# A change to a kernel

A Trainium2 kernel in raw Bass. Each change is traced through the code before it is run; then its result is given, and at the end why.

## The kernel

This version passes the check below. Parts that the changes do not touch are left out, as marked.

~~~python
from contextlib import ExitStack
import concourse.bass as bass
from concourse import mybir
from concourse.alu_op_type import AluOpType as ALU
F32 = mybir.dt.float32
F32R = mybir.dt.float32r
BF16 = mybir.dt.bfloat16
I32 = mybir.dt.int32
ACT = mybir.ActivationFunctionType
AXIS = mybir.AxisListType
P = 128
BATCH, S, D = 32, 256, 256
F, E, R = 1024, 8, 16
STAGES = 6
ER = E * R
SC = S // P
DC = D // P
FC = F // P
TILE = 512
KT = TILE // P
TILES = BATCH * S // TILE
# ... lines 22 to 24 left out
RING = 4
S_RING = 3
GROUP = 4
GCOLS = GROUP * SC
RSQRT_SEED = float(0x5F3759DF)
def adaln_moe_ffn(nc, x, side, itok, embed, norm_w, w1, w3, w2, gate_w, a1, b1, a3, b3, a2, b2, out):
    ctx = ExitStack()
    with ctx:
        def sem(name):
            return ctx.enter_context(nc.semaphore(name))
# ... lines 35 to 38 left out
        bank = [ctx.enter_context(nc.psum_tensor(f"bank{k}", [P, 512], F32)) for k in range(8)]
        t_scratch = nc.dram_tensor("t_scratch", [BATCH * P, DC * S], F32, kind="Internal").ap()
        hot_scratch = nc.dram_tensor("hot_scratch", [2, E, COLS, P], BF16, kind="Internal").ap()
        scale_scratch = nc.dram_tensor("scale_scratch", [2, COLS, P], F32, kind="Internal").ap()
        sb(ctx, "pad_w", [P, 352])
        ident = sb(ctx, "ident", [P, P])
# ... lines 45 to 49 left out
        a2T = split("a2T", [P, FC, ER])
# ... lines 51 to 56 left out
        gateT = sb(ctx, "gateT", [P, DC, E])
# ... lines 58 to 76 left out
        gate_in = sb(ctx, "gate_in", [E, D])
# ... lines 78 to 97 left out
        kv = [sb(early, f"kv{k}", [P, SC, D]) for k in range(RING)]
# ... lines 99 to 106 left out
        embed_in = sb(early, "embed_in", [STAGES, S])
        itok_in = sb(early, "itok_in", [STAGES, BATCH], I32)
# ... lines 109 to 115 left out
        mask1 = [sb(late, f"mask1_{k}", [ER, TILE], BF16) for k in range(2)]
        mask_d = [sb(late, f"mask_d{k}", [ER, TILE], BF16) for k in range(2)]
# ... lines 118 to 126 left out
        act_br = [sb(late, f"act_br{k}", [P, TILE]) for k in range(2)]
# ... lines 128 to 130 left out
        br_hi = [sb(late, f"br_hi{k}", [P, TILE], F32R) for k in range(2)]
        br_lo = [sb(late, f"br_lo{k}", [P, TILE], F32R) for k in range(2)]
        z_a = sb(late, "z_a", [ER, TILE])
        z_b = sb(late, "z_b", [ER, TILE])
        z_hi = sb(late, "z_hi", [ER, TILE], F32R)
        z_lo = sb(late, "z_lo", [ER, TILE], F32R)
        y_scaled = sb(late, "y_scaled", [P, KT // 2, D])
# ... lines 138 to 144 stand in the diff
        w1_rest_loaded = sem("w1_rest_loaded")
        w3_loaded = sem("w3_loaded")
# ... lines 147 to 151 left out
        gate_wT_ready = sem("gate_wT_ready")
        gate_w_copied = sem("gate_w_copied")
# ... lines 154 to 160 left out
        kv_loaded = sems("kv_loaded", RING)
# ... lines 162 to 211 left out
        s_hi_ready = sem("s_hi_ready")
        br_hi_ready = sem("br_hi_ready")
        down_in_ready = sem("down_in_ready")
        z_done = sem("z_done")
# ... lines 216 to 221 stand in the diff
        z_hi_ready = sem("z_hi_ready")
        z_lo_ready = sem("z_lo_ready")
# ... lines 224 to 229 left out
        def f32(ap):
            return ap.bitcast(F32)
        jobs = []
        def nw_at(c):
            return nw[:, c:c + 1]
        a13_in = (a1_in, a3_in)
        jobs.append(([(128 * (2 * c + w), 128, a13_in[w][:, c * P:(c + 1) * P], ER)
                      for c in range(DC) for w in range(2)],
                     [(256 * c, 256, a13T[0][:, c].rearrange("p w e -> p (w e)"),
                       a13T[1][:, c].rearrange("p w e -> p (w e)"), nw_at(c)) for c in range(DC)]))
        for src, dst in ((w1_in, w1T), (w3_in, w3T)):
            for c in range(DC):
                for j0 in range(0, FC, 4):
                    jobs.append(([(128 * k, 128, src[:, j0 + k, c * P:(c + 1) * P], P) for k in range(4)],
# ... lines 244 to 252 left out
        for src, dst in ((b1_by_j, b1T), (b3_by_j, b3T)):
            for j0 in range(0, FC, 4):
                jobs.append(([(128 * k, 128, src[:, j0 + k].rearrange("p e r -> p (e r)"), P) for k in range(4)],
# ... lines 256 to 258 left out
        for j0 in range(0, FC, 4):
            jobs.append(([(128 * k, 128, a2_in[:, j0 + k:F:FC], ER) for k in range(4)],
                         [(0, 512, a2T[0][:, j0:j0 + 4].rearrange("p j e -> p (j e)"),
                           a2T[1][:, j0:j0 + 4].rearrange("p j e -> p (j e)"), 1.0)]))
# ... lines 263 to 266 left out
        JOBS_PER_STEP = 2
        HEAD_JOBS = 1
# ... lines 269 to 275 stand in the diff
            first = HEAD_JOBS + JOBS_PER_STEP * c
# ... lines 277 to 282 stand in the diff
        TILE_STEPS = range(ROWS_STEP + 1, ROWS_STEP + 7)
        T0_STEPS = range(27, 29)
# ... lines 285 to 291 left out
        def chunk_no(c, j=0):
            return FC * c + j
        def s_at(c, j):
            k = chunk_no(c, j) % S_RING
            return s_hi[k], s_lo[k]
# ... lines 297 to 301 left out
        y_bank, sa_bank, ba_bank = (bank[4], bank[5]), bank[6], bank[7]
        @block.sync
        def _(sp):
# ... lines 305 to 308 left out
            def load_xs(c):
                if c >= RING:
                    sp.wait_ge(q_ready, c - RING + 1)
                sp.dma_start(x_in[c % RING][:, :, :], x_rows[bass.ds(SC * c, SC)].rearrange("k p d -> p k d")
                             ).then_inc(xs_loaded[c % RING], 16)
            def load_kv(c):
                if c >= RING:
                    sp.wait_ge(value_lo_ready, c - RING + 1)
                sp.dma_start(kv[c % RING][:, :, :], side_rows[bass.ds(SC * c, SC)].rearrange("k p d -> p k d")
                             ).then_inc(kv_loaded[c % RING], 16)
            def store(c):
                sp.wait_ge(oT_copied, c + 1)
                sp.dma_start(t_scratch[bass.ds(P * c, P), :].rearrange("p (n s) -> p n s", s=P).rearrange(
                             "p (d h) s -> p d h s", d=DC), oT[c % 2][:, :, :, 0:P]
                             ).then_inc(t_stored[c % 2], 16)
            def store_rows(r):
                sp.wait_ge(rows_copied, r + 1)
                cols = bass.ds(GCOLS * r, GCOLS)
                sp.dma_start(hot_scratch[:, :, cols].rearrange("w e c n -> (w e) c n"), hot_rows[:, :]
                             ).then_inc(rows_stored, 16)
                sp.dma_start(scale_scratch[:, cols], scale_rows[:, :]).then_inc(rows_stored, 16)
            def step(c):
                if c + 3 < BATCH:
                    load_kv(c + 3)
# ... lines 333 to 343 stand in the diff
            load_xs(2)
            sp.dma_start(w1_in[:, :, P:2 * P], w1_cols[:, :, P:2 * P]).then_inc(w1_rest_loaded, 16)
            load_kv(2)
            sp.dma_start(w3_in[:, :, :], w3.rearrange("(p j) d -> p j d", j=FC)).then_inc(w3_loaded, 16)
            load_xs(3)
            load_kv(3)
            sp.dma_start(w2_in[:, :, :], w2.rearrange("(c p) f -> p c f", p=P)).then_inc(w2_loaded, 16)
            sp.dma_start(b1_in[:, :, :], b1.rearrange("e (p j) r -> p e (j r)", j=FC)).then_inc(b_loaded, 16)
            sp.dma_start(b3_in[:, :, :], b3.rearrange("e (p j) r -> p e (j r)", j=FC)).then_inc(b_loaded, 16)
            load_xs(4)
            sp.dma_start(a2_in[:, :], a2.rearrange("e r f -> (e r) f")).then_inc(a2_loaded, 16)
            for c in range(DC):
                sp.dma_start(b2_in[:, c], b2[:, c * P:(c + 1) * P, :].rearrange("e p r -> p e r")
# ... lines 357 to 359 left out
            def load_t(c):
                par = c % 2
                sp.dma_start(t_in[par][:, :, :, :].rearrange("p b c s -> p b (c s)"),
                             t_seqs[bass.ds(2 * c, 2)].rearrange("b p n -> p b n")
                             ).then_inc(tile_loaded[par], 16)
            def load_masks(c):
                par, cols = c % 2, bass.ds(KT * c, KT)
                for w, dst in enumerate((mask1, mask_d)):
                    rows = hot_scratch[w, :, cols].rearrange("e k n -> e (k n)").unsqueeze(1)
                    sp.dma_start(dst[par][:, :], rows.to_broadcast([E, R, TILE])).then_inc(tile_loaded[par], 16)
            def load_scales(c):
                par, cols = c % 2, bass.ds(KT * c, KT)
                for w, dst in enumerate((rho, rstd)):
                    row = scale_scratch[w, cols].rearrange("k n -> (k n)")
                    sp.dma_start(dst[par][:, :], row.partition_broadcast(P)).then_inc(tile_loaded[par], 16)
            def load_tile(c):
                sp.wait_ge(z_lo_ready, c - 1)
                sp.wait_ge(t_lo_ready, c - 1)
                load_t(c)
                sp.wait_ge(rows_stored, 32 * (c // 2 + 1))
                load_masks(c)
                load_scales(c)
            def load_tile_part(k):
                c = k // 3
                if k == 0:
                    sp.wait_ge(wT_ready, JOBS)
                    for p in range(2):
                        sp.wait_ge(t_stored[p], 32)
                    load_t(c)
                    store_rows(0)
                if k == 1:
                    sp.wait_ge(rows_stored, 32)
# ... lines 392 to 404 left out
            def store_out(c):
                half = KT // 2
                for ready, k in ((out_a_ready, 0), (out_b_ready, half)):
                    sp.wait_ge(ready, c + 1)
                    sp.dma_start(out_rows[bass.ds(KT * c + k, half)].rearrange("k p d -> p k d"),
                                 x_out[c % 2][:, k:k + half, :]).then_inc(out_stored[c % 2], 16)
            def last_store_out(c):
                for k in range(KT):
                    sp.wait_ge(out_block_ready, k + 1)
                    sp.dma_start(out_rows[KT * c + k], x_out[c % 2][:, k, :]).then_inc(out_stored[c % 2], 16)
            def stored(c):
                sp.wait_ge(out_stored[c % 2], 32 * (c // 2 + 1))
# ... lines 417 to 421 left out
            for k in range(2):
                sp.wait_ge(t_stored[k], 16 * BATCH // 2)
            sp.wait_ge(gate_ready, BATCH)
# ... lines 425 to 439 left out
            sp.wait_ge(out_stored[(TILES - 1) % 2], 32 * (TILES // 2 - 1) + 16 * KT)
        @block.gpsimd
        def _(pool):
            nc.gpsimd.memset(ident[:, :], 0.0).then_inc(const_ready, 1)
# ... lines 444 to 450 left out
            def value_low(c):
                pool.wait_ge(value_hi_ready, c + 1)
                hi, lo = value[c % 2]
# ... lines 454 to 463 left out
            def place_gate(k):
                pool.wait_ge(gate_w_copied, 1)
# ... lines 466 to 483 left out
            for c in range(BATCH):
# ... lines 485 to 487 left out
                if c in B_STEPS:
                    src, dst = ((b1_in, b1_by_j), (b3_in, b3_by_j))[c - B_STEPS[0]]
                    pool.wait_ge(b_loaded, 16 * B_LOADS)
# ... lines 491 to 493 left out
            def v_low(c, k):
                pool.wait_ge(v_hi_ready, v_count(c, k))
                nc.gpsimd.tensor_tensor(v_lo[k][:, :], v_full[k][:, :], f32(v_hi[k][:, :]),
                                        ALU.subtract).then_inc(v_lo_ready, 1)
# ... lines 498 to 514 left out
            add_residual(TILES - 2)
        @block.scalar
        def _(act):
# ... lines 518 to 524 stand in the diff
                nc.scalar.activation(qT[c % 2][0][:, :], qT_bank[:, :], ACT.Copy).then_inc(qT_hi_ready, 1)
                nc.scalar.activation(kT[c % 2][0][:, :], kT_bank[:, :], ACT.Copy).then_inc(kT_hi_ready, 1)
            def first_qk_high():
                act.wait_ge(kT_ready, 1)
                nc.scalar.activation(kT[0][0][:, :], kT_bank[:, :], ACT.Copy).then_inc(kT_hi_ready, 1)
                act.wait_ge(qkT_ready, 1)
                nc.scalar.activation(qT[0][0][:, :], qT_bank[:, :], ACT.Copy).then_inc(qT_hi_ready, 1)
            def value_high(c):
                act.wait_ge(kv_loaded[c % RING], 16 * (c // RING + 1))
                nc.scalar.activation(value[c % 2][0][:, :, :], kv[c % RING][:, :, :], ACT.Copy
                                     ).then_inc(value_hi_ready, 1)
            def exp(c):
                act.wait_ge(max_ready, c + 1)
                for h in range(SC):
                    last = nc.scalar.activation(prob[c % 2][:, h, :], score_bank[:, h * S:(h + 1) * S], ACT.Exp,
                                                bias=neg_max[c % 2][:, h:h + 1],
                                                accum_out=row_sum[:, SC * c + h:SC * c + h + 1])
                last.then_inc(prob_ready, 1)
            def probT_high(c):
                act.wait_ge(probT_ready, c + 1)
                nc.scalar.activation(probT[c % 2][0][:, :], probT_bank[:, :], ACT.Copy).then_inc(probT_hi_ready, 1)
            def copy_oT(c):
# ... lines 547 to 549 left out
                nc.scalar.activation(oT[c % 2][:, :, :, 0:P].rearrange("p d h s -> p (d h) s"),
                                     o_bank[:, :].rearrange("p (n s) -> p n s", s=P), ACT.Copy).then_inc(oT_copied, 1)
# ... lines 552 to 554 left out
            def copy_rows(r, src, first=False):
                act.wait_ge(rows_ready, r + 1)
                if not first:
# ... lines 558 to 570 stand in the diff
                if jobs_here and c == 0:
# ... lines 572 to 588 stand in the diff
                step(c, c in JOB_STEPS)
                if c == ROUTE_STEP + 7:
                    exp_gap(0)
            def t_high(c):
                act.wait_ge(t_scaled_ready, c + 1)
                nc.scalar.activation(of_tile(t_hi[c % 2][:, :, :]), by_half(t_in[c % 2][:, :, :, :]), ACT.Copy
                                     ).then_inc(t_hi_ready, 1)
            def v_high(c, k):
                act.wait_ge(v_ready, v_count(c, k))
                nc.scalar.activation(v_hi[k][:, :], v_full[k][:, :], ACT.Copy).then_inc(v_hi_ready, 1)
            def first_silu(c, j):
                act.wait_ge(h1_first, chunk_no(c, j) + 1)
                nc.scalar.activation(silu_a[j % 2][:, :], h1_bank[j % 2][:, :], ACT.Silu).then_inc(silu_a_ready, 1)
            def second_silu(c, j):
                act.wait_ge(h1_second, chunk_no(c, j) + 1)
                nc.scalar.activation(silu_b[:, :], h1_bank[j % 2][:, :], ACT.Silu).then_inc(silu_b_ready, 1)
            def down_high(c, j):
                n = chunk_no(c, j)
                if n >= 2:
                    act.wait_ge(z_done, n - 1)
                act.wait_ge(act_br_ready, n + 1)
                nc.scalar.activation(br_hi[j % 2][:, :], act_br[j % 2][:, :], ACT.Copy).then_inc(br_hi_ready, 1)
# ... lines 611 to 613 left out
                nc.scalar.activation(s_at(c, j)[0][:, :], act_s[j % 2][:, :], ACT.Copy).then_inc(s_hi_ready, 1)
            def z_high(c):
                act.wait_ge(z_ready, c + 1)
                nc.scalar.activation(z_hi[:, :], z_a[:, :], ACT.Copy).then_inc(z_hi_ready, 1)
            def last_z_high(c):
                for h in range(2):
                    act.wait_ge(z_ready, c + h + 1)
                    cols = slice(h * TILE // 2, (h + 1) * TILE // 2)
                    nc.scalar.activation(z_hi[:, cols], z_a[:, cols], ACT.Copy).then_inc(z_hi_ready, 1)
# ... lines 623 to 629 left out
            def act_tile(c, first=False, last=False, routes=False):
# ... lines 631 to 634 left out
                else:
                    second_silu(c - 1, FC - 1)
                    act.wait_ge(h3_second, chunk_no(c))
# ... lines 638 to 642 left out
                for j in range(1, FC):
# ... lines 644 to 647 left out
                    if j == FC - 1 and last:
                        act.wait_ge(act_b_ready, chunk_no(c, j))
# ... lines 650 to 659 left out
            def first_t_high(dc):
                act.wait_ge(t_scaled_ready, 1)
                last = nc.scalar.activation(t_hi[0][:, dc].rearrange("p (b s) -> p b s", b=2), t_in[0][:, :, dc],
                                            ACT.Copy)
# ... lines 664 to 670 left out
            end = TILES - 1
            for c in range(TILES):
                act_tile(c, first=c == 0, last=c == end, routes=c in ROUTE_TILES)
            down_high(end, FC - 1)
            last_z_high(end)
# ... lines 676 to 682 stand in the diff
            nc.vector.tensor_scalar(stage_hot[:, :], itok_f[:, :], stage_id[:, 0:1], None, ALU.is_equal
                                    ).then_inc(stage_ready, 1)
            dve.wait_ge(bias_ready, 1)
            nc.vector.tensor_copy(bias[:, :, :].rearrange("p h b -> p (h b)"), bias_bank[:, 0:SC * BATCH]
                                  ).then_inc(bias_copied, 1)
            dve.wait_ge(bias_copied, 1)
# ... lines 689 to 695 stand in the diff
                if c >= 2:
                    dve.wait_ge(qkT_ready, c - 1)
# ... lines 698 to 703 left out
            def qk_low(c):
                dve.wait_ge(qT_hi_ready, c + 1)
                nc.vector.tensor_tensor(qT[c % 2][1][:, :], qT_bank[:, :], f32(qT[c % 2][0][:, :]), ALU.subtract)
                dve.wait_ge(kT_hi_ready, c + 1)
                nc.vector.tensor_tensor(kT[c % 2][1][:, :], kT_bank[:, :], f32(kT[c % 2][0][:, :]), ALU.subtract
                                        ).then_inc(qkT_lo_ready, 1)
            def first_qk_low():
                dve.wait_ge(kT_hi_ready, 1)
                nc.vector.tensor_tensor(kT[0][1][:, :], kT_bank[:, :], f32(kT[0][0][:, :]), ALU.subtract
                                        ).then_inc(kT_lo_ready, 1)
                dve.wait_ge(qT_hi_ready, 1)
                nc.vector.tensor_tensor(qT[0][1][:, :], qT_bank[:, :], f32(qT[0][0][:, :]), ALU.subtract
                                        ).then_inc(qkT_lo_ready, 1)
            def row_max(c):
                dve.wait_ge(scores_ready, c + 1)
                nc.vector.tensor_reduce(neg_max[c % 2][:, :], score_bank[:, :].rearrange("p (h t) -> p h t", h=SC),
                                        AXIS.X, ALU.max, negate=True).then_inc(max_ready, 1)
            def probT_low(c):
                dve.wait_ge(probT_hi_ready, c + 1)
                nc.vector.tensor_tensor(probT[c % 2][1][:, :], probT_bank[:, :], f32(probT[c % 2][0][:, :]),
                                        ALU.subtract).then_inc(probT_lo_ready, 1)
            def keep_gate(c):
                dve.wait_ge(gate_ready, c + 1)
                cols = bass.ds(SC * c, SC)
# ... lines 728 to 747 left out
            def route_copy(r):
                cols = bass.ds(GCOLS * r, GCOLS)
# ... lines 750 to 791 left out
            def route_gap(r):
                link(r, 27, nc.vector.tensor_tensor(g_t[:, :], g_top2[:, :], g_top1[:, :], ALU.subtract))
                nc.vector.tensor_tensor(g_t[:, :], g_t[:, :], scales[:, 1], ALU.mult).then_inc(gap_ready, 1)
# ... lines 795 to 808 left out
            def load_weight(c, buffer_used=True):
# ... lines 810 to 812 left out
                nc.vector.tensor_scalar(rt[c % 2][:, :], w_first[:, bass.ds(KT * c, KT)], 1.0, None,
                                        ALU.mult).then_inc(rt_ready, 1)
            def beside(c):
# ... lines 816 to 837 left out
                    scale_t(0, 0)
                if c == T0_STEPS[1]:
# ... lines 840 to 846 stand in the diff
                    weight_low(jobs_of(c)[0])
                if c >= 2:
                    keep_gate(c - 2)
# ... lines 850 to 855 stand in the diff
                    weight_low(jobs_of(c)[1])
                beside(c)
# ... lines 858 to 862 left out
            def mask_u(c, first=False):
# ... lines 864 to 868 left out
                for k in v_order(c):
                    u = (h1_bank[0], h3_bank[0])[k % 2]
                    m = (mask1, mask_d)[k // 2][c % 2]
                    nc.vector.tensor_tensor(v_full[k][:, :], u[:, :], m[:, :], ALU.mult).then_inc(v_ready, 1)
            def first_act(c, j):
                dve.wait_ge(h3_first, chunk_no(c, j) + 1)
                dve.wait_ge(silu_a_ready, chunk_no(c, j) + 1)
                nc.vector.tensor_tensor(act_a[j % 2][:, :], silu_a[j % 2][:, :], h3_bank[j % 2][:, :], ALU.mult
                                        ).then_inc(act_a_ready, 1)
            def second_act(c, j):
                n = chunk_no(c, j)
                dve.wait_ge(h3_second, n + 1)
                dve.wait_ge(silu_b_ready, n + 1)
                nc.vector.tensor_tensor(act_b[:, :], silu_b[:, :], h3_bank[j % 2][:, :], ALU.mult
                                        ).then_inc(act_b_ready, 1)
                dve.wait_ge(act_b_ready, n + 1)
                nc.vector.tensor_tensor(act_br[j % 2][:, :], act_b[:, :], rho[c % 2][:, :], ALU.mult
                                        ).then_inc(act_br_ready, 1)
                dve.wait_ge(act_br_ready, n + 1)
# ... lines 888 to 911 stand in the diff
                    nc.vector.tensor_tensor(z_lo[:, cols], z_a[:, cols], f32(z_hi[:, cols]), ALU.subtract
                                            ).then_inc(z_lo_ready, 1)
            def mask_z(c):
                n = c + 1
                dve.wait_ge(z_done, chunk_no(c, FC))
                nc.vector.tensor_tensor(z_b[:, :], ba_bank[:, :], mask_d[c % 2][:, :], ALU.mult).then_inc(z_b_ready, 1)
                nc.vector.tensor_tensor(z_a[:, :], sa_bank[:, :], mask1[c % 2][:, :], ALU.mult).then_inc(z_a_ready, 1)
                dve.wait_ge(z_b_ready, n)
                dve.wait_ge(z_a_ready, n)
                nc.vector.tensor_tensor(z_a[:, :], z_a[:, :], z_b[:, :], ALU.add).then_inc(z_ready, 1)
                dve.wait_ge(z_hi_ready, n)
                nc.vector.tensor_tensor(z_lo[:, :], z_a[:, :], f32(z_hi[:, :]), ALU.subtract).then_inc(z_lo_ready, 1)
            def add_residual(c, half, ready):
                dve.wait_ge(y_ready, 2 * c + half + 1)
                dve.wait_ge(x_loaded[c % 2], 16 * (c // 2 + 1))
                for h in range(KT // 2):
                    k = half * KT // 2 + h
                    last = nc.vector.scalar_tensor_tensor(x_out[c % 2][:, k, :], y_bank[half][:, h * D:(h + 1) * D],
                                                          rt[c % 2][:, k:k + 1], x_out[c % 2][:, k, :],
                                                          ALU.mult, ALU.add)
                last.then_inc(ready, 1)
            def last_add_residual(c):
                dve.wait_ge(x_loaded[c % 2], 16 * (c // 2 + 1))
                for k in range(KT):
                    dve.wait_ge(y_ready, 2 * c + k // 2 + 1)
                    nc.vector.scalar_tensor_tensor(x_out[c % 2][:, k, :], y_bank[k // 2][:, k % 2 * D:(k % 2 + 1) * D],
                                                   rt[c % 2][:, k:k + 1], x_out[c % 2][:, k, :],
                                                   ALU.mult, ALU.add).then_inc(out_block_ready, 1)
            def dve_tile(c, first=False, last=False, routes=False):
# ... lines 941 to 947 left out
                for j in range(1, FC):
# ... lines 949 to 961 left out
                    down_low(c, j - 1)
# ... lines 963 to 975 left out
                step(c, c in JOB_STEPS)
            end = TILES - 1
# ... lines 978 to 984 stand in the diff
        def _(pe):
            def product(dst, w, x_parts, start, stop, grouped=True):
                (w_hi, w_lo), (x_hi, x_lo) = w, x_parts
                nc.tensor.matmul(dst, w_hi, x_hi, start=start, stop=False, skip_group_check=not grouped)
                nc.tensor.matmul(dst, w_hi, x_lo, start=False, stop=False, skip_group_check=not grouped)
                return nc.tensor.matmul(dst, w_lo, x_hi, start=False, stop=stop, skip_group_check=not grouped)
            def at(parts, *index):
                return parts[0][index], parts[1][index]
            ALL = slice(None)
            def keep_clock(n):
# ... lines 995 to 1003 stand in the diff
                                        stage_hot[:, :], start=True, stop=True)
            last.then_inc(bias_ready, 1)
            def weight_job(n):
                if n == A13_JOB:
                    pe.wait_ge(a13_loaded, 16 * A13_LOADS)
# ... lines 1009 to 1018 left out
                    pe.wait_ge(w2_loaded, 16)
                if n == A2_JOB:
# ... lines 1021 to 1030 stand in the diff
                    for h in range(SC):
                        last = nc.tensor.transpose(dst[:, dc * S + h * P:dc * S + (h + 1) * P],
                                                   src[:, h, dc * P:(dc + 1) * P], ident[:, :])
                return last
            def transpose_qk(c):
                pe.wait_ge(q_ready, c + 1)
                transpose_seq(q[c % 2], qT_bank)
                pe.wait_ge(kv_loaded[c % RING], 16 * (c // RING + 1))
                transpose_seq(kv[c % RING], kT_bank).then_inc(qkT_ready, 1)
            def first_transpose_qk():
                pe.wait_ge(kv_loaded[0], 16)
                transpose_seq(kv[0], kT_bank).then_inc(kT_ready, 1)
                for h, ready in enumerate((q_half_ready, q_ready)):
                    pe.wait_ge(ready, 1)
                    for dc in range(DC):
                        last = nc.tensor.transpose(qT_bank[:, dc * S + h * P:dc * S + (h + 1) * P],
                                                   q[0][:, h, dc * P:(dc + 1) * P], ident[:, :])
# ... lines 1048 to 1080 left out
            def attend(c):
                pe.wait_ge(value_lo_ready, c + 1)
                pe.wait_ge(probT_lo_ready, c + 1)
                for dc in range(DC):
                    for tc in range(SC):
                        last = product(o_bank[:, dc * S:(dc + 1) * S],
                                       at(value[c % 2], ALL, tc, slice(dc * P, (dc + 1) * P)),
                                       at(probT[c % 2], ALL, slice(tc * S, (tc + 1) * S)), tc == 0, tc == SC - 1)
                last.then_inc(o_ready, 1)
            def gate(c, first=False):
# ... lines 1091 to 1095 left out
                for h in range(SC):
                    for dc in range(DC):
                        last = nc.tensor.matmul(gate_bank[:, h * GATE_STRIDE:(h + 1) * GATE_STRIDE],
                                                oT[c % 2][:, dc, h, 0:P], oT[c % 2][:, dc, h, 0:GATE.stop],
                                                start=(dc == 0), stop=(dc == DC - 1))
                last.then_inc(gate_ready, 1)
            def transpose_rows(r, dst):
                pe.wait_ge(rho_ready, r + 1)
# ... lines 1104 to 1109 stand in the diff
                else:
                    scores(c)
                if c + 1 < BATCH:
                    transpose_qk(c + 1)
                if jobs_here:
# ... lines 1115 to 1120 stand in the diff
                    pe.wait_ge(gate_w_copied, 1)
                if c >= 1:
                    attend(c - 1)
                transpose_prob(c)
# ... lines 1125 to 1135 stand in the diff
                step(c, c in JOB_STEPS)
            pe.wait_ge(w_lo_ready, JOBS)
# ... lines 1138 to 1140 left out
            def low_rank(c):
                pe.wait_ge(t_lo_ready, c + 1)
                for w, dst in ((0, h1_bank[0]), (1, h3_bank[0])):
                    for dc in range(DC):
                        last = product(dst[:, :], at(a13T, ALL, dc, w), (t_hi[c % 2][:, dc], t_lo[c % 2][:, dc]),
                                       dc == 0, dc == DC - 1)
                last.then_inc(u_ready, 1)
            def first_expert(c, j):
                f = slice(j * P, (j + 1) * P)
                for wT, bT, dst, k, done in ((w1T, b1T, h1_bank[j % 2], 0, h1_first),
# ... lines 1151 to 1153 left out
                    for dc in range(DC):
                        product(dst[:, :], at(wT, ALL, dc, f), (t_hi[c % 2][:, dc], t_lo[c % 2][:, dc]), dc == 0, False)
                    if j == 0:
                        pe.wait_ge(v_lo_ready, v_count(c, k))
                    product(dst[:, :], at(bT, ALL, f), (v_hi[k][:, :], v_lo[k][:, :]), False, True).then_inc(done, 1)
            def second_expert(c, j):
                if j == 0:
                    pe.wait_ge(v_lo_ready, 4 * c + 4)
                pe.wait_ge(act_a_ready, chunk_no(c, j) + 1)
                f = slice(j * P, (j + 1) * P)
                for bT, dst, k, done in ((b1T, h1_bank[j % 2], 2, h1_second), (b3T, h3_bank[j % 2], 3, h3_second)):
                    product(dst[:, :], at(bT, ALL, f), (v_hi[k][:, :], v_lo[k][:, :]), False, True, grouped=False
# ... lines 1166 to 1168 left out
            def down_y(c, j):
                pe.wait_ge(down_in_ready, chunk_no(c, j) + 1)
                for k in range(KT):
# ... lines 1172 to 1182 stand in the diff
                pe.wait_ge(z_lo_ready, c + 1)
                for k in range(KT):
                    if last_tile and k == KT // 2:
                        pe.wait_ge(z_lo_ready, c + 2)
                    last = product(y_block(k), at((z_hi, z_lo), ALL, slice(k * P, (k + 1) * P)),
                                   at(b2T, ALL, ALL), False, True, grouped=False)
# ... lines 1189 to 1193 left out
            def pe_tile(c, first=False, last=False, routes=False, routed=False):
                n = chunk_no(c)
# ... lines 1196 to 1203 left out
                else:
                    second_expert(c - 1, FC - 1)
                    down_z(c - 1, FC - 2).then_inc(z_done, 1)
                first_expert(c, 0)
                for j in range(1, FC):
                    if not (first and j == 1):
# ... lines 1210 to 1215 stand in the diff
                        gate(BATCH - 1)
                    if j == FC - 1 and last:
# ... lines 1218 to 1225 stand in the diff
                    if j == 3 and not first:
                        wait_y_read(c - 1)
                    if j >= 2:
                        down_z(c, j - 2).then_inc(z_done, 1)
# ... lines 1230 to 1232 left out
                    if j % 2 == 1 and j > 1:
                        down_y(c, j - 3)
                        down_y(c, j - 2)
# ... lines 1236 to 1244 stand in the diff
        'L0_ffn_w2', 'L0_ffn_gate_w', 'L0_ffn_a1', 'L0_ffn_b1', 'L0_ffn_a3', 'L0_ffn_b3', 'L0_ffn_a2', 'L0_ffn_b2']
def kernel(**inputs):
# ... lines 1247 to 1259 left out
~~~

## The check

Each version is built for the chip and then run in the instruction-level simulator with its race detector on. The run must end, and the outputs must be finite and agree with the reference within bounds. A version can fail by a data race, a semaphore race, a deadlock, NaN or inf, wrong values, a read of memory that it has not written, or a refusal by the build. The simulator fills memory that was never written with NaN and refuses most reads of bytes that still belong to an earlier tile.

## Change 1, to the kernel above

~~~diff
--- before.py
+++ after.py
@@ -138,7 +138,8 @@
         x_out = [sb(late, f"x_out{k}", [P, KT, D]) for k in range(2)]
         warm_ready = sem("warm_ready")
         const_ready = sem("const_ready")
-        stage_loaded = sem("stage_loaded")
+        itok_loaded = sem("itok_loaded")
+        embed_loaded = sem("embed_loaded")
         gate_loaded = sem("gate_loaded")
         a13_loaded = sem("a13_loaded")
         w1_loaded = sem("w1_loaded")
@@ -216,6 +217,7 @@
         y_done = sem("y_done")
         z_in_ready = sem("z_in_ready")
         sa_ready = sem("sa_ready")
+        last_br_ready = sem("last_br_ready")
         z_a_ready = sem("z_a_ready")
         z_b_ready = sem("z_b_ready")
         z_ready = sem("z_ready")
@@ -269,7 +271,7 @@
         JOB_STEPS = range((JOBS - HEAD_JOBS + JOBS_PER_STEP - 1) // JOBS_PER_STEP)
         B_STEPS = range(3, 5)
         A13_JOB, W1_JOB, W3_JOB = 0, 1, 5
-        B_LOADS, STAGE_LOADS, GATE_LOADS, A13_LOADS, B2_LOADS = 2, 2, 2, 2, 2
+        B_LOADS, GATE_LOADS, A13_LOADS, B2_LOADS = 2, 2, 2, 2
         ROUTE_STEP = JOB_STEPS[-1] + 1
         TILE_LOADS = 16 * 5
         def jobs_of(c):
@@ -277,6 +279,9 @@
             return range(first, min(first + JOBS_PER_STEP, JOBS))
         qT_bank, kT_bank, score_bank, probT_bank, o_bank, gate_bank, row_bank, bias_bank = bank
         w_bank = bank[6:8]
+        EXTRA_JOB = 3
+        def job_bank(n):
+            return gate_bank if n == EXTRA_JOB else w_bank[n % 2]
         GATE_STRIDE = P + E
         DVE_BIAS = 4
         ROWS_STEP = ROUTE_STEP + 10
@@ -333,11 +338,11 @@
                 if c + 4 < BATCH:
                     load_xs(c + 4)
                 store(c - 1)
+            sp.dma_start(itok_in[:, :], itok.partition_broadcast(STAGES)).then_inc(itok_loaded, 16)
             load_xs(0)
-            load_kv(0)
-            load_xs(1)
             sp.dma_start(a1_in[:, :], a1.rearrange("e r d -> (e r) d")).then_inc(a13_loaded, 16)
             sp.dma_start(a3_in[:, :], a3.rearrange("e r d -> (e r) d")).then_inc(a13_loaded, 16)
+            load_xs(1)
             load_kv(1)
             w1_cols = w1.rearrange("(p j) d -> p j d", j=FC)
             sp.dma_start(w1_in[:, :, 0:P], w1_cols[:, :, 0:P]).then_inc(w1_loaded, 16)
@@ -518,7 +523,7 @@
             def weight_high(n):
                 act.wait_ge(wT_ready, n + 1)
                 for col, cols, hi, lo, scale in jobs[n][1]:
-                    last = nc.scalar.activation(hi, w_bank[n % 2][:, col:col + cols], ACT.Copy, scale=scale)
+                    last = nc.scalar.activation(hi, job_bank(n)[:, col:col + cols], ACT.Copy, scale=scale)
                 last.then_inc(w_hi_ready, 1)
             def qk_high(c):
                 act.wait_ge(qkT_ready, c + 1)
@@ -558,13 +563,24 @@
                     act.wait_ge(rows_stored, 32 * r)
                 nc.scalar.activation(hot_rows[:, :], src[:, 0:P], ACT.Copy)
                 nc.scalar.activation(scale_rows[:, :], src[0:2 * GCOLS, P:2 * P], ACT.Copy).then_inc(rows_copied, 1)
+            def copy_gate():
+                act.wait_ge(gate_wT_ready, 1)
+                for c in range(DC):
+                    last = nc.scalar.activation(gateT[:, c, :], o_bank[:, c * E:(c + 1) * E], ACT.Copy,
+                                                scale=nw_at(c))
+                last.then_inc(gate_w_copied, 1)
             def step(c, jobs_here=False):
+                if c == 1:
+                    exp(c)
                 if c + 1 < BATCH:
                     qk_high(c + 1)
                 if jobs_here and c > 0:
                     weight_high(jobs_of(c)[0])
-                exp(c)
+                if c != 1:
+                    exp(c)
                 value_high(c)
+                if c == 0:
+                    copy_gate()
                 if c >= 1:
                     copy_oT(c - 1)
                 probT_high(c)
@@ -572,17 +588,13 @@
                     weight_high(jobs_of(c)[0])
                 if jobs_here and len(jobs_of(c)) == 2:
                     weight_high(jobs_of(c)[1])
-            act.dma_start(itok_in[:, :], itok.partition_broadcast(STAGES)).then_inc(stage_loaded, 16)
-            act.dma_start(embed_in[:, :], embed).then_inc(stage_loaded, 16)
-            act.dma_start(gate_in[:, :], gate_w).then_inc(gate_loaded, 16)
+            act.dma_start(embed_in[:, :], embed).then_inc(embed_loaded, 16)
+            act.dma_start(kv[0][:, :, :], side[0].rearrange("(k p) d -> p k d", p=P)).then_inc(kv_loaded[0], 16)
             act.dma_start(nw[:, :], norm_w.rearrange("(c p) -> p c", p=P),
                           allow_slow_non_contiguous=True).then_inc(gate_loaded, 16)
+            act.dma_start(gate_in[:, :], gate_w).then_inc(gate_loaded, 16)
             first_qk_high()
-            act.wait_ge(gate_wT_ready, 1)
-            for c in range(DC):
-                last = nc.scalar.activation(gateT[:, c, :], o_bank[:, c * E:(c + 1) * E], ACT.Copy,
-                                            scale=nw_at(c))
-            last.then_inc(gate_w_copied, 1)
+            act.wait_ge(gate_loaded, 16 * GATE_LOADS)
             for n in range(HEAD_JOBS):
                 weight_high(n)
             for c in range(ROWS_STEP):
@@ -676,7 +688,7 @@
         @block.vector
         def _(dve):
             nc.vector.memset(gram_diag[:, 0, :], 0.0).then_inc(warm_ready, 1)
-            dve.wait_ge(stage_loaded, 16 * STAGE_LOADS)
+            dve.wait_ge(itok_loaded, 16)
             dve.wait_ge(const_ready, 4)
             nc.vector.tensor_copy(itok_f[:, :], itok_in[:, :]).then_inc(stage_ready, 1)
             dve.wait_ge(stage_ready, 1)
@@ -689,7 +701,7 @@
             def weight_low(n):
                 dve.wait_ge(w_hi_ready, n + 1)
                 for col, cols, hi, lo, scale in jobs[n][1]:
-                    last = nc.vector.scalar_tensor_tensor(lo, w_bank[n % 2][:, col:col + cols], scale, f32(hi),
+                    last = nc.vector.scalar_tensor_tensor(lo, job_bank(n)[:, col:col + cols], scale, f32(hi),
                                                           ALU.mult, ALU.subtract)
                 last.then_inc(w_lo_ready, 1)
             def add_first_bias(c):
@@ -840,7 +852,8 @@
                     scale_t(0, 1)
                     load_weight(0, buffer_used=False)
             def step(c, jobs_here=False):
-                row_max(c)
+                if c != 1:
+                    row_max(c)
                 if c + 1 < BATCH:
                     qk_low(c + 1)
                 if jobs_here and c > 0:
@@ -850,6 +863,8 @@
                 if c + 2 < DVE_BIAS:
                     add_first_bias(c + 2)
                 probT_low(c)
+                if c == 0:
+                    row_max(1)
                 if jobs_here and c == 0:
                     weight_low(jobs_of(c)[0])
                 if jobs_here and len(jobs_of(c)) == 2:
@@ -888,24 +903,27 @@
                 dve.wait_ge(act_a_ready, n + 1)
                 nc.vector.tensor_tensor(act_s[j % 2][:, :], act_a[j % 2][:, :], act_br[j % 2][:, :], ALU.add
                                         ).then_inc(act_s_ready, 1)
-            def down_low(c, j):
+            def down_low(c, j, last=False):
                 n = chunk_no(c, j)
                 dve.wait_ge(br_hi_ready, n + 1)
-                nc.vector.tensor_tensor(br_lo[j % 2][:, :], act_br[j % 2][:, :], f32(br_hi[j % 2][:, :]), ALU.subtract)
+                low = nc.vector.tensor_tensor(br_lo[j % 2][:, :], act_br[j % 2][:, :], f32(br_hi[j % 2][:, :]),
+                                              ALU.subtract)
+                if last:
+                    low.then_inc(last_br_ready, 1)
                 dve.wait_ge(s_hi_ready, n + 1)
                 hi, lo = s_at(c, j)
                 nc.vector.tensor_tensor(lo[:, :], act_s[j % 2][:, :], f32(hi[:, :]), ALU.subtract
                                         ).then_inc(down_in_ready, 1)
             def last_mask_z(c):
+                dve.wait_ge(z_in_ready, 1)
+                nc.vector.tensor_tensor(z_b[:, :], ba_bank[:, :], mask_d[c % 2][:, :], ALU.mult).then_inc(z_b_ready, 1)
                 dve.wait_ge(sa_ready, 1)
-                nc.vector.tensor_tensor(z_a[:, :], sa_bank[:, :], mask1[c % 2][:, :], ALU.mult).then_inc(z_a_ready, 1)
-                dve.wait_ge(z_in_ready, 1)
                 halves = [slice(h * TILE // 2, (h + 1) * TILE // 2) for h in range(2)]
                 for h, cols in enumerate(halves):
-                    nc.vector.tensor_tensor(z_b[:, cols], ba_bank[:, cols], mask_d[c % 2][:, cols], ALU.mult
-                                            ).then_inc(z_b_ready, 1)
-                    dve.wait_ge(z_a_ready, c + 1)
-                    dve.wait_ge(z_b_ready, c + h + 1)
+                    nc.vector.tensor_tensor(z_a[:, cols], sa_bank[:, cols], mask1[c % 2][:, cols], ALU.mult
+                                            ).then_inc(z_a_ready, 1)
+                    dve.wait_ge(z_b_ready, c + 1)
+                    dve.wait_ge(z_a_ready, c + h + 1)
                     nc.vector.tensor_tensor(z_a[:, cols], z_a[:, cols], z_b[:, cols], ALU.add).then_inc(z_ready, 1)
                 for h, cols in enumerate(halves):
                     dve.wait_ge(z_hi_ready, c + h + 1)
@@ -978,7 +996,7 @@
             for c in range(TILES):
                 dve_tile(c, first=c == 0, last=c == end, routes=c in ROUTE_TILES)
             second_act(end, FC - 1)
-            down_low(end, FC - 1)
+            down_low(end, FC - 1, last=True)
             last_mask_z(end)
             last_add_residual(end)
         @block.tensor
@@ -995,9 +1013,9 @@
                 for _ in range(n):
                     nc.tensor.matmul(probT_bank[:, 0:P], gram_diag[:, 0, :], gram_diag[:, 0, :], start=True, stop=True)
             pe.wait_ge(warm_ready, 1)
-            keep_clock(6)
+            keep_clock(5)
             pe.wait_ge(const_ready, 4)
-            pe.wait_ge(stage_loaded, 16 * STAGE_LOADS)
+            pe.wait_ge(embed_loaded, 16)
             pe.wait_ge(stage_ready, 2)
             for h in range(SC):
                 last = nc.tensor.matmul(bias_bank[:, h * BATCH:(h + 1) * BATCH], embed_in[:, h * P:(h + 1) * P],
@@ -1021,10 +1039,10 @@
                     pe.wait_ge(a2_loaded, 16)
                 if n == B2_JOB:
                     pe.wait_ge(b2_loaded, 16 * B2_LOADS)
-                if n >= 2:
+                if n >= 2 and n != EXTRA_JOB:
                     pe.wait_ge(w_lo_ready, n - 1)
                 for col, cols, src, rows in jobs[n][0]:
-                    last = nc.tensor.transpose(w_bank[n % 2][0:P, col:col + cols], src, ident[0:rows, 0:rows])
+                    last = nc.tensor.transpose(job_bank(n)[0:P, col:col + cols], src, ident[0:rows, 0:rows])
                 last.then_inc(wT_ready, 1)
             def transpose_seq(src, dst):
                 for dc in range(DC):
@@ -1104,6 +1122,12 @@
                 nc.tensor.transpose(dst[:, 0:P], hots[:, :, :, :].rearrange("p w e c -> p (w e c)"), ident[:, :])
                 nc.tensor.transpose(dst[0:2 * GCOLS, P:2 * P], scales[:, :, :].rearrange("p w c -> p (w c)"),
                                     ident[:, :]).then_inc(rows_ready, 1)
+            def transpose_gate():
+                pe.wait_ge(gate_loaded, 16 * GATE_LOADS)
+                for c in range(DC):
+                    last = nc.tensor.transpose(o_bank[:, c * E:(c + 1) * E], gate_in[:, c * P:(c + 1) * P],
+                                               ident[0:E, 0:E])
+                last.then_inc(gate_wT_ready, 1)
             def step(c, jobs_here=False):
                 if c == 0:
                     first_scores()
@@ -1115,6 +1139,7 @@
                     weight_job(jobs_of(c)[0])
                 if jobs_here and c == 0:
                     weight_job(jobs_of(c)[1])
+                    transpose_gate()
                 if c >= 2:
                     gate(c - 2, first=c == 2)
                 if c == 1:
@@ -1125,11 +1150,6 @@
                 if jobs_here and c > 0 and len(jobs_of(c)) == 2:
                     weight_job(jobs_of(c)[1])
             first_transpose_qk()
-            pe.wait_ge(gate_loaded, 16 * GATE_LOADS)
-            for c in range(DC):
-                last = nc.tensor.transpose(o_bank[:, c * E:(c + 1) * E], gate_in[:, c * P:(c + 1) * P],
-                                           ident[0:E, 0:E])
-            last.then_inc(gate_wT_ready, 1)
             for n in range(HEAD_JOBS):
                 weight_job(n)
             for c in range(ROWS_STEP):
@@ -1172,11 +1192,19 @@
                     last = product(y_block(k), at(s_at(c, j), ALL, slice(k * P, (k + 1) * P)),
                                    at(w2T, ALL, j), j == 0 and k % 2 == 0, False, grouped=False)
                 last.then_inc(y_done, 1)
-            def down_z(c, j, last=False):
+            def last_down_z(c, j):
+                (hi, lo), (s_high, s_low) = at(a2T, ALL, j), at(s_at(c, j), ALL, ALL)
+                pe.wait_ge(last_br_ready, 1)
+                product(ba_bank[:, :], (hi, lo), (br_hi[j % 2][:, :], br_lo[j % 2][:, :]), False, True
+                        ).then_inc(z_in_ready, 1)
+                pe.wait_ge(s_hi_ready, chunk_no(c, j) + 1)
+                nc.tensor.matmul(sa_bank[:, :], hi, s_high, start=False, stop=False)
+                nc.tensor.matmul(sa_bank[:, :], lo, s_high, start=False, stop=False)
                 pe.wait_ge(down_in_ready, chunk_no(c, j) + 1)
-                sa = product(sa_bank[:, :], at(a2T, ALL, j), at(s_at(c, j), ALL, ALL), j == 0, j == FC - 1)
-                if last:
-                    sa.then_inc(sa_ready, 1)
+                nc.tensor.matmul(sa_bank[:, :], hi, s_low, start=False, stop=True).then_inc(sa_ready, 1)
+            def down_z(c, j):
+                pe.wait_ge(down_in_ready, chunk_no(c, j) + 1)
+                product(sa_bank[:, :], at(a2T, ALL, j), at(s_at(c, j), ALL, ALL), j == 0, j == FC - 1)
                 return product(ba_bank[:, :], at(a2T, ALL, j), (br_hi[j % 2][:, :], br_lo[j % 2][:, :]),
                                j == 0, j == FC - 1)
             def finish_y(c, last_tile=False):
@@ -1210,6 +1238,8 @@
                         pe.wait_ge(act_b_ready, n + j - 1)
                     first_expert(c, j)
                     if j == 2 and not first:
+                        down_y(c - 1, FC - 2)
+                        down_y(c - 1, FC - 1)
                         finish_y(c - 1)
                     second_expert(c, j - 1)
                     if j == 1 and first:
@@ -1218,8 +1248,6 @@
                         second_expert(c, j)
                     if j == 1 and not first:
                         down_z(c - 1, FC - 1).then_inc(z_done, 1)
-                        down_y(c - 1, FC - 2)
-                        down_y(c - 1, FC - 1)
                     if j == 2 and first:
                         pe.wait_ge(gate_read, BATCH)
                         pe.wait_ge(rows_copied, 1)
@@ -1236,9 +1264,9 @@
             end = TILES - 1
             for c in range(TILES):
                 pe_tile(c, first=c == 0, last=c == end, routes=c in ROUTE_TILES, routed=c - 1 in ROUTE_TILES)
+            down_z(end, FC - 2).then_inc(z_done, 1)
+            last_down_z(end, FC - 1)
             down_y(end, FC - 2)
-            down_z(end, FC - 2).then_inc(z_done, 1)
-            down_z(end, FC - 1, last=True).then_inc(z_in_ready, 1)
             down_y(end, FC - 1)
             finish_y(end, last_tile=True)
 _INS = ['x', 'fside_BxSxS_0', 'itok_B_0_5', 'L0_cond_braak_embed', 'L0_ffn_norm_w', 'L0_ffn_w1', 'L0_ffn_w3',
~~~

### Trace

1. Hunks in order.
 - `stage_loaded` is split into `itok_loaded` and `embed_loaded`. `last_br_ready` is added and `STAGE_LOADS` goes.
 - `EXTRA_JOB = 3` sends job 3's transposes to `gate_bank` (bank 5). The other jobs keep banks 6 and 7.
 - SP now loads `itok_in` first, then xs0, a1, a3, xs1, kv1. `kv[0]` moves to the ACT queue.
 - ACT: `weight_high` uses `job_bank`. `copy_gate` moves into step 0. `exp(1)` leads step 1. The `nw` and `gate_in` loads swap, and a `gate_loaded` wait is added.
 - DVE: waits `itok_loaded`. `weight_low` uses `job_bank`. `row_max(1)` moves to step 0. `down_low` gains `last`, and `last_mask_z` is reordered.
 - PE: 5 clock matmuls and an `embed_loaded` wait. Job 3 loses its `w_lo_ready` wait. `transpose_gate` moves into step 0. `last_down_z` is new. `down_y(c-1, 6/7)` moves from j=1 to j=2. The tail is reordered.

2. Stage loads. `itok_in` is read by the DVE copy into `itok_f`, after `dve.wait_ge(itok_loaded, 16)`. One DMA increments that semaphore, by 16. `embed_in` is read by the bias matmuls after `embed_loaded` 16, again from one DMA. `stage_hot` is covered by `stage_ready` 2. Both reads have their own full count.

3. Does `kv[0]` on ACT break the ring? The DMA writes `[P, 2, 256]` from `side[0]`, and the input's name gives batch × S × S. The shape lines are left out; `side_rows` fits the same reading. `kv_loaded[0]` gets 16 from ACT. The next increment is `load_kv(4)` on SP, behind `value_lo_ready` 1. That follows `value_hi_ready` 1, which follows ACT's own wait for 16. PE's `first_transpose_qk` read of kv[0] is also a matter for load 4. Pool's `value_low(0)` does not order PE by itself, but SP's guard is unchanged. `load_kv(4)` is issued in `step(1)`, and any wait there or in the left-out lines is as before. The writer's queue changes only for the first fill, and that fill has no earlier reader.

4. `nw` before use. `weight_high(0)` scales by `nw_at(c)`. The removed `gate_wT_ready` wait used to cover this. Now `act.wait_ge(gate_loaded, 16 * GATE_LOADS)` = 32 stands directly before it, and two DMAs of 16 make exactly 32. DVE's `weight_low(0)` follows `w_hi_ready`. PE's `transpose_gate` waits for the same 32 before reading `gate_in`.

5. `o_bank` with the gate transpose moved. PE step 0 runs first scores, transpose_qk(1), job 1, job 2, transpose_gate, transpose_prob(0). ACT step 0 runs qk_high(1), exp(0), value_high(0), copy_gate, probT_high(0), jobs 1 and 2. Could `attend(0)` overwrite `o_bank` before `copy_gate` reads it? In PE step 1, `pe.wait_ge(gate_w_copied, 1)` stands before `attend(c - 1)`, so no.
 Is there a cycle? PE's job 2 waits `w_lo_ready` 1, which is job 0. DVE must do that before its step 0, since the printed step 0 only does jobs 1 and 2 after `probT_low(0)`. DVE's head lines are left out, but this dependency is older than the change. PE does not wait for `copy_gate` in step 0, so `probT_high(0)` is reached. Pool's `place_gate` waits longer. What precedes it is left out; PE needs Pool's `value_lo_ready` only at `attend(0)`, after PE has already issued the gate transpose. No loop closes there.

6. Job 3 in bank 5. Jobs: head 0; step 0 has 1, 2; step 1 has 3, 4; step 2 has 5, 6. Job 3 writes bank 5, which nothing printed has used earlier. Job 4 writes bank 6 after `w_lo_ready` 3 (jobs 0, 1, 2 finished), and its predecessor there is job 2. Job 5 writes bank 7 after 4, and its predecessor is job 1. The first `gate` writes bank 5 in PE step 2. Must it wait for job 3's readers? The code has `weight_job(jobs_of(c)[0])` ahead of `gate(c - 2, ...)`, and for n = 5 that waits `w_lo_ready` 4: jobs 0 to 3 have been read by DVE, and by ACT before it. PE takes its waits in order, so the gate's `start` matmuls come after. A transpose leaves nothing the gate's dc=0 `start=True` would add to.

7. `row_max(1)` and `exp(1)`. DVE step 0 becomes row_max(0), qk_low(1), add_first_bias(2), probT_low(0), row_max(1), weight_low(1), weight_low(2). `row_max(1)` needs PE's `scores(1)`, first in PE step 1. Before it PE needs prob 0 and the low parts of q/k 1, both issued earlier on ACT and DVE. PE does not need jobs 1 or 2 low before `scores(1)`; job 3's removed wait comes later anyway. ACT finishes weight_high(1) and (2) from `wT_ready` 2 and 3, then `exp(1)` waits `max_ready` 2. `qk_high(2)` follows, needing `qkT_ready` 3: PE's transpose_qk(2) needs `q_ready` 3 from add_first_bias(2), which is before `row_max(1)`. DVE step 1 skips row_max and does qk_low(2). Step 2 uses row_max(2), with count 3. Each row_max is issued once, in order.

8. Moved `down_y`. Let tile c start at chunk n0. Chunks n0-2 and n0-1 now have their `s` read at j=2, after `first_expert(c, 2)`. The ring has 3 slots: chunk n0 reuses n0-3, whose down_y ran at j=7 of the earlier tile. Chunk n0+1 reuses n0-2. Does ACT's write of `s_hi` for n0+1 block PE before down_y? That write follows `act_br_ready` for n0+1, so `second_expert(c, 1)`, which PE issues after `finish_y`. PE needs only `act_b_ready` n0+1 for `first_expert(c, 2)`, that is second_act(c, 0). So no cycle. The ring guard is in left-out lines 611 to 613, but the printed chain gives further cover: second_expert(c, 1) is behind both down_y calls, and TensorE matmuls complete in program order, so its completion implies theirs. `y_bank` is still finished before `wait_y_read(c-1)` at j=3.

9. Tail. After j=7 the z chunks up to 5 and y chunks up to 5 are done. `down_high(end, 7)` waits `z_done` 126 of chunk number 127, and chunk 125 supplies it. The slot for chunk 127 belonged to 124, done by down_y at j=7. So `down_z(end, 6)` followed by `last_down_z` cannot starve ACT. `last_br_ready` is incremented by br_lo's write, which itself follows `br_hi_ready`; both operands are safe. `s_high` is read after `s_hi_ready` 128 and `s_low` after `down_in_ready` 128. The three sa products are hi·high, lo·high, hi·low: the same set, with `start=False` and a final `stop=True`. `ba_bank` stops likewise.

10. `last_mask_z`, c = 15. `z_b_ready` was 15 and one whole-tile write makes 16 = c+1. `z_a_ready` goes to 16 and 17 = c+h+1. DVE reads bank 7 only after `z_in_ready`, when PE writes only banks 6, 4 and 5; it reads bank 6 after `sa_ready`, when PE writes 4 and 5. No bank conflict arises. Each VectorE product has one PSUM input. `z_ready` is still raised twice, as `last_z_high` expects. ACT's old z_a read of tile 14 was passed through `z_hi_ready` in `mask_z`.

11. Weighing. No fault was found. The riskiest new access is job 3 in `gate_bank` against the first gate matmul. It closes on `pe.wait_ge(w_lo_ready, n - 1)` for job 5, ahead of `gate(0)`. The remaining doubt lies in left-out lines: Pool's order around `place_gate`, the shape of `side`, and any remaining use of the old names. The forecast is a pass.

Verdict before the run: it passes the check (chance of passing: 87 in 100).

### Result

The version passed the check. It also gave the right result on a Trainium2 chip.

## Why change 1 passed

A near version failed with a data race:

~~~text
RaceCondition: Single-core race (core 0)
READ(s_hi1) without proper synchronization with prior op WRITE(s_hi1) which is Activation instruction #913, but this READ is only synchronized with Activation instructions through #912.
Prior Instruction I-2999 : ACT Activation wait:S[y_done]>=125 out=[dt.float32r@s_hi1_set:[[512, 128], [1, 512]]] in=[dt.float32@act_s1_set:[[512, 128], [1, 512]], 0, 1, 0] func=ActivationFunctionType.Copy  update:S[s_hi_ready]++1
[cut]
~~~

From that version to this one:

~~~diff
--- before.py
+++ after.py
@@ -1198,4 +1198,5 @@
                 product(ba_bank[:, :], (hi, lo), (br_hi[j % 2][:, :], br_lo[j % 2][:, :]), False, True
                         ).then_inc(z_in_ready, 1)
+                pe.wait_ge(s_hi_ready, chunk_no(c, j) + 1)
                 nc.tensor.matmul(sa_bank[:, :], hi, s_high, start=False, stop=False)
                 nc.tensor.matmul(sa_bank[:, :], lo, s_high, start=False, stop=False)
~~~

The easiest place to break was `last_down_z`. It no longer waits for `down_in_ready` before its first sa matmuls.

At the end, `chunk_no(15, 7)` is 127, and 127 % 3 = 1, so `s_high` is `s_hi1`. ACT writes `br_hi` first and then `s_hi1`. `last_br_ready` comes from the DVE subtraction behind `br_hi_ready`, so it proves only the first of these two writes. The line `pe.wait_ge(s_hi_ready, chunk_no(c, j) + 1)` waits for 128 and covers the second. `down_in_ready` 128 then covers `s_low`.

The near version lacks exactly that wait. Its message says the read of `s_hi1` is synchronised with Activation only through #912, while the write is #913 (I-2999). That write waits `y_done` >= 125, which fits chunk 127 taking over the slot of chunk 124. #912 is likely the last `br_hi` copy. The reader is not named; likely it is the first sa matmul.

The deciding rule, from code and message, is that a wait on one ACT result does not cover the next one. The near version on a chip: not run.

The other moves hold too: job 5's wait for `w_lo_ready` 4 precedes `gate(0)` on `gate_bank`, and `gate_w_copied` precedes `attend(0)`.

The trace in hindsight. Step 9 decided it: "`s_high` is read after `s_hi_ready` 128" is the very wait that the near version lacks. It did not say that `last_br_ready` alone leaves the `s_hi` write open, and step 11 ranked `gate_bank` as riskier.

Step 3 leaves PE's read of `kv[0]` against load 4 to "SP's guard is unchanged". The printed chain closes it: `value_high(0)` comes after `exp(0)` on ACT, which needs scores made after that transpose.

Among the steps resting on left-out lines or a guess: 3 (shape of `side`), 5 (DVE head, `place_gate`), 7 (who raises `q_ready`), 8 (ring guard; the message's `y_done` wait now shows it). The pass settles these doubts for the simulator, and the chip run gave the right result.

To carry over. When one wait for a set of operands is split so that matmuls can start earlier, list each operand of each matmul and the wait that covers its own write; a semaphore that proves an earlier write on the same engine does not cover the next.
